# A change to a kernel

A Trainium2 kernel in raw Bass. Each change is traced through the code before it is run; then its result is given, and at the end why.

## The inputs

The reference program's inputs, by name, type and shape:

~~~text
L0_attn_x: float32 [8, 512, 128]
L0_attn_Wq: float32 [128, 1024]
L0_attn_bq: float32 [1024]
L0_attn_Wk: float32 [128, 64]
L0_attn_bk: float32 [64]
L0_attn_Wv: float32 [128, 64]
L0_attn_bv: float32 [64]
L0_attn_Wo: float32 [1024, 128]
L0_attn_bo: float32 [128]
L0_ffn_gate_w: float32 [128, 8]
L0_ffn_gate_b: float32 [8]
L0_ffn_w1: float32 [8, 128, 128]
L0_ffn_b1: float32 [8, 128]
L0_ffn_w2: float32 [8, 128, 128]
L0_ffn_b2: float32 [8, 128]
L0_ffn_w3: float32 [8, 128, 128]
L0_ffn_b3: float32 [8, 128]
~~~

## The kernel

This version passes the check below. Parts that the changes do not touch are left out, as marked.

~~~python
from contextlib import ExitStack
import concourse.bass as bass
from concourse import mybir
F32 = mybir.dt.float32
F32R = mybir.dt.float32r
ALU = mybir.AluOpType
ACT = mybir.ActivationFunctionType
AX = mybir.AxisListType
P = 128
EPS = 1e-5
def wait(engine, semaphore, value):
    if isinstance(value, int) and value <= 0:
        return
    engine.wait_ge(semaphore, value)
def at(start, count=1):
    return slice(start, start + count) if isinstance(start, int) else bass.ds(start, count)
def macaron_kernel(nc, x, Wq, bq, Wk, bk, Wv, bv, Wo, bo, gate_w, gate_b, w1, b1, w2, b2, w3, b3, out):
    B, S, D = x.shape
    E = gate_w.shape[1]
    DK = Wk.shape[1]
    H = Wq.shape[1] // DK
    TPB = S // P
    NT = B * TPB
    NCH = H * DK // P
    SLOT = 32
    GROUPS = B // TPB
    QUADS = H // TPB
    HPQ = H // QUADS
    STEPS = HPQ * TPB
    SCALE = float(DK) ** -0.5
    assert D == P and E == 8 and DK == 64 and TPB == 4 and HPQ == 4
    with ExitStack() as ctx:
        def sb(name, shape, dt=F32):
            return ctx.enter_context(nc.sbuf_tensor(name, shape, dt))
        def bank(name):
            return ctx.enter_context(nc.psum_tensor(name, [P, 512], F32))
        def sem(name):
            return ctx.enter_context(nc.semaphore(name))
        xs = sb("xs", [P, NT, D])
        ident = sb("ident", [P, P])
        ones = sb("ones", [P, P])
        whi = sb("whi", [P, 3, E, P], F32R)
        wlo = sb("wlo", [P, 3, E, P], F32R)
        wqhi = sb("wqhi", [P, H * DK], F32R)
        wqlo = sb("wqlo", [P, H * DK], F32R)
        gws = sb("gws", [P, SLOT])
        wks = sb("wks", [P, 2 * DK])
        wvs = sb("wvs", [P, DK])
        wos = sb("wos", [P, NCH, D])
        R_B1, R_B2, R_B3, R_BQ, R_BO, R_BK, ROWS = 0, E, 2 * E, 3 * E, 3 * E + NCH, 3 * E + NCH + 1, 3 * E + NCH + 2
        bcol = sb("bcol", [P, ROWS])
# ... lines 52 to 54 left out
        prio = sb("prio", [P, E])
        stats = sb("stats", [P, NT, 6])
        mean = sb("mean", [P, NT])
        mdif = sb("mdif", [P, NT])
        var = sb("var", [P, NT])
        sq = sb("sq", [P, NT])
# ... lines 61 to 67 stand in the diff
        gst = sb("gst", [P, GROUPS, 4])
        tm = sb("tm", [P, NT])
        indp = sb("indp", [P, NT, SLOT])
        picksT = sb("picksT", [P, 2, B, P])
        indT, wT = (picksT[:, u] for u in range(2))
        t1 = xn[:, :, :, :].rearrange("p u j d -> p u (j d)")
        t2 = sb("t2", [P, 2, S])
        wraw = [picksT[:, 0, :, :].rearrange("p b t -> p (b t)"), picksT[:, 1, :, :].rearrange("p b t -> p (b t)"),
                t2[:, :, :].rearrange("p u s -> p (u s)"), wos[:, :, :].rearrange("p c n -> p (c n)")]
        vacc = sb("vacc", [P, E, B])
# ... lines 78 to 84 stand in the diff
        wp = wb1[:, 3:5, :].rearrange("p u s -> p (u s)").rearrange("p (t e) -> p t e", e=SLOT)
        def small(k):
            return wb1[:, 5 + k // 2, 256 * (k % 2):256 * (k % 2 + 1)].rearrange("p (t e) -> p t e", e=E)
        pt, ta, tb, oh1, oh2, wtok = (small(k) for k in range(6))
        brow = wb1[0:ROWS, 4, 0:P]
        QA = sb("QA", [P, QUADS, HPQ, S], F32R)
# ... lines 91 to 97 left out
        mT = KBn_mT[DK:DK + STEPS, 0:P]
        Vh = sb("Vh", [P, TPB, 3, DK], F32R)
# ... lines 100 to 106 stand in the diff
        xaT = t1[:, 1, :]
# ... lines 108 to 110 left out
        zc = t2[0:HPQ * 16, 0, TPB * DK:TPB * DK + S // 16]
        rc = t2[0:HPQ * 16, 0, TPB * DK + S // 16:TPB * DK + 2 * S // 16]
# ... lines 113 to 128 stand in the diff
        s_id0 = sem("ident_zeroed")
        s_id = sem("ident_ready")
        s_bt = sem("bias_transposed")
        s_bc = sem("bias_columns")
        s_nb3 = sem("negated_b3")
        s_stats = sem("token_stats")
        s_ln = sem("ln_chain")
        s_var = sem("variance_ready")
        s_std = sem("std_ready")
        def ffn_sems(f):
            names = ("xn_done", "xn_transposed", "xnT_ready", "logits_done", "gate_chain", "logits_biased",
# ... lines 140 to 146 stand in the diff
        s_axn = sem("a_xn_done")
        s_x0f, s_x0d = sem("x0_filled"), sem("x0_drained")
        s_x1f, s_x1d = sem("x1_filled"), sem("x1_drained")
        s_khi = sem("k_high")
# ... lines 151 to 155 left out
        s_st, s_exp, s_pv = sem("scoresT_done"), sem("exp_done"), sem("pv_done")
        s_xal = sem("xa_low")
        s_lop, s_lod = sem("exp_low_by_pool"), sem("exp_low_by_dve")
        s_oz = sem("head_taken")
# ... lines 160 to 165 stand in the diff
        def x0_use(b, idx):
            return X0_START + X0_PER_B * b + idx
        def x1_use(b, idx):
            return X1_PER_B * b + idx
        def x0_of_q(b, i, ch):
# ... lines 171 to 182 stand in the diff
            first, last = (isinstance(b, int) and b == e for e in (0, B - 1))
# ... lines 184 to 190 left out
        X1_ALL = X1_PER_B * B
        LAG = 3
# ... lines 193 to 225 left out
        def before(b, i, n, steps):
# ... lines 227 to 232 stand in the diff
                body(b, True, True)
            body(B - 1, True, False)
        @block.sync
# ... lines 236 to 248 stand in the diff
            for j in range(TPB):
                sp.dma_start(gbc[SLOT * j:SLOT * j + E, :], gate_b.rearrange("(e c) -> e c", c=1)).then_inc(s_gb, 16)
            for k, a in enumerate((w1, w2, w3)):
                sp.dma_start(wraw[k].rearrange("p (e o) -> p e o", e=E), a.rearrange("e d o -> d e o")).then_inc(s_wf, 16)
# ... lines 253 to 257 left out
            def weights_out(f):
                s = F[f]
                sp.wait_ge(s["wT_ready"], 2)
# ... lines 261 to 269 stand in the diff
                load_wb(0, 0)
                sp.wait_ge(s["wb_loaded"], 16)
                sp.wait_ge(s["wsum_done"], 1)
# ... lines 273 to 281 left out
            def send_sums(b, i):
# ... lines 283 to 290 left out
                wait(sp, s_rc, g + 1)
                sp.dma_start(rzd[i % 2].rearrange("u h (q r) -> (u h q) r", q=16), rc).then_inc(s_rzd, 16)
                wait(sp, s_rzd, 16 * (g + 1))
# ... lines 294 to 299 stand in the diff
                        if i:
# ... lines 301 to 317 left out
        def _(pool):
# ... lines 319 to 327 left out
            def exp_low(b, i, n):
                N = STEPS * (QUADS * b + i) + n
                pool.wait_ge(s_exp, N + 1)
                pool.tensor_tensor(Pl[:, n % PD, :], PT[:, n % PD, :], Ph[:, n % PD, :].bitcast(F32), ALU.subtract
                                   ).then_inc(s_lop, 1)
# ... lines 333 to 349 stand in the diff
                    pool.wait_ge(s["h2_high"], m + 1)
                    pool.tensor_tensor(h2l[:, e % 2, :], t2[:, e % 2, :], h2h[:, e % 2, :].bitcast(F32), ALU.subtract
                                       ).then_inc(s["h2_ready"], 1)
                def body(b):
                    for e in range(E):
# ... lines 355 to 362 stand in the diff
                def body(b, has_prev, has_next):
                    for i in range(QUADS):
                        for n in range(STEPS):
                            if n % TPB != TPB - 1:
                                exp_low(b, i, n)
                            for stage, arg in side_steps(i, n, has_prev, has_next):
                                if stage == "q_copy":
                                    q_copy(b + arg[0], *arg[1:])
# ... lines 371 to 379 stand in the diff
        @block.tensor
# ... lines 381 to 417 stand in the diff
                        q = b % TPB
                        mm = pe.transpose(banks[b // TPB][:, P * q:P * (q + 1)],
# ... lines 420 to 424 left out
            def experts(f):
# ... lines 426 to 434 left out
                def layer2(e, m):
                    pe.wait_ge(s["h1_ready"], m + 1)
                    wait(pe, s["relu2_done"], m - 1)
                    product(psP[e % 2][:, :], 1, e, h1h[:, e % 2, :], h1l[:, e % 2, :]).then_inc(s["l2_done"], 1)
                def layer3(e, m):
                    pe.wait_ge(s["h2_ready"], m + 1)
# ... lines 441 to 447 stand in the diff
                layer1(0, 0, 0)
# ... lines 449 to 465 left out
            def update(f):
                s = F[f]
                pe.wait_ge(s["v_ready"], 1)
                pe.wait_ge(s["wsum_done"], 1)
# ... lines 470 to 477 stand in the diff
                wait(pe, s_x1d, x1_of_xt(b))
# ... lines 479 to 485 left out
            def v_proj(b):
                wait(pe, s_x0d, x0_of_v(b))
                for j in range(TPB):
                    mm = pe.matmul(X0[:, DK * j:DK * (j + 1)], xaT[:, P * j:P * (j + 1)], wvs[:, :], start=True, stop=True)
                mm.then_inc(s_x0f, 1)
            def q_proj(b, i, ch):
                c = 2 * i + ch
                wait(pe, s_x0d, x0_of_q(b, i, ch))
                if ch == 0:
                    pe.wait_ge(s_xal, b + 1)
                cols = slice(P * c, P * (c + 1))
                pe.matmul(X0[:, :], wqhi[:, cols], XA[:, 0, :], start=True, stop=False)
                pe.matmul(X0[:, :], wqhi[:, cols], XA[:, 1, :], start=False, stop=False)
# ... lines 499 to 506 stand in the diff
# ... lines 507 to 526 left out
            def weigh(b, i, n):
# ... lines 528 to 541 left out
                pe.matmul(ps, vh, Pl[:, n % PD, :], start=False, stop=(t == TPB - 1)).then_inc(s_pv, 1)
# ... lines 543 to 549 stand in the diff
                    mm.then_inc(s_x1f, 1)
            def y_back(b):
                wait(pe, s_x1d, x1_of_yt(b))
                for j in range(TPB):
# ... lines 554 to 571 stand in the diff
                            late = before(b, i, n, LAG) if n >= LAG or i or has_prev else None
# ... lines 573 to 592 left out
                            if late and n:
                                weigh(*late)
# ... lines 595 to 605 stand in the diff
# ... lines 606 to 608 left out
# ... lines 609 to 638 stand in the diff
# ... lines 639 to 698 left out
            def take_head(b, i, h):
                act.wait_ge(s_pv, TPB * (H * b + HPQ * i + h + 1))
                wait(act, s_sc, QUADS * b + i - 1)
                act.copy(OZ[:, HPQ * (i % 2) + h, :], psO[h % 2][:, :]).then_inc(s_oz, 1)
# ... lines 703 to 713 stand in the diff
                        for n in range(STEPS):
# ... lines 715 to 724 left out
                            if n % TPB == LAG and (n > LAG or i or has_prev):
# ... lines 726 to 739 stand in the diff
        def _(dve):
# ... lines 741 to 754 left out
            def ln_link(ins):
                ln_count[0] += 1
                ins.then_inc(s_ln, 1)
                dve.wait_ge(s_ln, ln_count[0])
            def tile_stats(b):
                for j in range(TPB):
# ... lines 761 to 826 stand in the diff
                                    ).then_inc(s["indT_ready"], 1)
                dve.wait_ge(s["picks_transposed"], 2 * GROUPS + 1)
                dve.tensor_reduce(wsum[:, :], psX[0][:, 0:NT * E].rearrange("p (t e) -> p e t", e=E), AX.X, ALU.add
# ... lines 830 to 835 stand in the diff
# ... lines 836 to 860 left out
            def update(f):
                s = F[f]
                count = [0]
                def link(ins):
                    count[0] += 1
                    ins.then_inc(s["v_chain"], 1)
                    dve.wait_ge(s["v_chain"], count[0])
# ... lines 868 to 873 left out
                dve.tensor_scalar(vrep[:, :, 0:E], vv[:, 0:1, :].to_broadcast([P, TPB, E]), 0.5, None, ALU.mult
                                  ).then_inc(s["v_ready"], 1)
                dve.wait_ge(s["v_transposed"], 1)
# ... lines 877 to 891 stand in the diff
                    t = at(TPB * b + j)
                    ins = dve.tensor_scalar(xn[:, 0, j, :], xs[:, t, :].rearrange("p o d -> p (o d)"), mean[:, t], rstd[:, t],
# ... lines 894 to 899 left out
            def v_bias(b):
                wait(dve, s_x0f, x0_of_v(b) + 1)
                wait(dve, s_vsw, b)
                dve.tensor_tensor(Vn, X0[:, 0:TPB * DK].rearrange("p (j d) -> p j d", j=TPB),
                                  bvb[:, :].unsqueeze(1).to_broadcast([P, TPB, DK]), ALU.add).then_inc(s_x0d, 1)
            def q_low(b, i, ch, r):
                c = 2 * i + ch
                wait(dve, s_qhi, 2 * (QUADS * b + i) + ch + 1)
                rows = slice(DK * r, DK * (r + 1))
                ins = dve.scalar_tensor_tensor(out=QA[DK:2 * DK, i, 2 * ch + r, :], in0=X0[rows, :],
                                               scalar=bcol[rows, R_BQ + c:R_BQ + c + 1], in1=QA[0:DK, i, 2 * ch + r, :],
                                               op0=ALU.add, op1=ALU.subtract)
                if r == 1:
                    ins.then_inc(s_x0d, 1)
# ... lines 914 to 920 left out
            def switch_keys(b):
                wait(dve, s_st, H * TPB * b)
                wait(dve, s_x0d, x0_of_k(b) + 1)
                dve.tensor_copy(KA[:, :], KAn[:, :])
                dve.tensor_copy(KB[0:DK, :], KBn).then_inc(s_ksw, 1)
# ... lines 926 to 935 left out
            def exp_low(b, i, n):
                g = QUADS * b + i
                dve.wait_ge(s_exp, STEPS * g + n + 1)
                dve.tensor_tensor(Pl[:, n % PD, :], PT[:, n % PD, :], Ph[:, n % PD, :].bitcast(F32), ALU.subtract
                                  ).then_inc(s_lod, 1)
            def reciprocals(b, i):
                g = QUADS * b + i
                wait(dve, s_zc, 16 * HPQ * (g + 1))
                wait(dve, s_rzd, 16 * g)
                dve.reciprocal(rc, zc).then_inc(s_rc, 1)
            def scale(b, i, par):
# ... lines 947 to 955 left out
                if par == 1:
                    ins.then_inc(s_sc, 1)
            def add_y(b):
                wait(dve, s_x1f, x1_of_yt(b) + 1)
# ... lines 960 to 980 stand in the diff
# ... lines 981 to 984 left out
                            for stage, arg in side_steps(i, n, has_prev, has_next):
# ... lines 986 to 1003 left out
                                elif stage == "max_row":
                                    max_turned(nb, ni)
                                    if i == 1 and has_prev:
                                        tile_stats(b - 1)
# ... lines 1008 to 1032 stand in the diff
_INS = ["L0_attn_x", "L0_attn_Wq", "L0_attn_bq", "L0_attn_Wk", "L0_attn_bk", "L0_attn_Wv", "L0_attn_bv", "L0_attn_Wo",
# ... lines 1034 to 1051 left out
~~~

## The check

Each version is built for the chip and then run in the instruction-level simulator with its race detector on. The run must end, and the outputs must be finite and agree with the reference within bounds. A version can fail by a data race, a semaphore race, a deadlock, NaN or inf, wrong values, a read of memory that it has not written, or a refusal by the build. The simulator fills memory that was never written with NaN and refuses most reads of bytes that still belong to an earlier tile.

## Change 1, to the kernel above

~~~diff
--- before.py
+++ after.py
@@ -61,7 +61,6 @@
         std = sb("std", [P, NT])
         rstd = sb("rstd", [P, NT])
         xn = sb("xn", [P, 2, TPB, D])
-        xnT = sb("xnT", [P, B, S])
         wb0 = sb("wb_even", [P, E, S], F32R)
         wb1 = sb("wb_odd", [P, E, S])
         wbs = (wb0[:, :, :].bitcast(F32), wb1[:, :, :])
@@ -78,7 +77,7 @@
         wsum = sb("wsum", [P, E])
         vv = sb("vv", [P, 2, E])
         vrep = sb("vrep", [P, TPB, SLOT])
-        VB = xn[:, 0, :, :]
+        VB = xn[:, 1, :, :]
         wd = nc.dram_tensor("wd", [E, B, TPB, P], F32, kind="Internal").ap()
         prs = wb1[:, 0:GROUPS, :]
         lgs = wb1[:, 2, :]
@@ -100,7 +99,7 @@
         Vl = sb("Vl", [P, TPB, 3, DK], F32R)
         mx = sb("mx", [P, 2, STEPS])
         rzd = nc.dram_tensor("rzd", [2, 2, 2, S], F32, kind="Internal").ap()
-        OT = xnT
+        OT = sb("OT_xnT", [P, NCH, S])
         PT = picksT[:, :, :, :].rearrange("p u b t -> p (u b t)").rearrange("p (n s) -> p n s", s=S)
         PD = 4
         Ph, Pl = wb0[:, 0:PD, :], wb0[:, PD:2 * PD, :]
@@ -113,16 +112,20 @@
         OZ = wb1
         xh = QB[:, 0:2, :, :].rearrange("p u h s -> p (u h) s")
         xl = QB[:, 2:4, :, :].rearrange("p u h s -> p (u h) s")
+        def xnT(f, b):
+            return PT[:, b % PD, :] if f else OT[:, b, :]
         h1h, h1l, h2h, h2l = (QA[:, k, 0:2, :] for k in range(4))
         psS = [bank("psS0"), bank("psS1")]
         psP = [bank("psP0"), bank("psP1")]
         psO = [bank("psO0"), bank("psO1")]
         X0, X1 = psX = [bank("psX0"), bank("psX1")]
+        update_banks = psS + psP + psO
         s_x = [sem(f"x_loaded{b}") for b in range(B)]
         s_wf = sem("split_weights_loaded")
         s_wh = sem("weights_high")
         s_wl = sem("weights_low")
         s_wa = sem("attn_weights_loaded")
+        s_wo = sem("Wo_loaded")
         s_rows = sem("bias_rows_loaded")
         s_gb = sem("gate_bias_loaded")
         s_zero = sem("zeroed")
@@ -140,7 +143,7 @@
                      "gate_exp", "probs_ready", "probs_transposed", "picked", "picks_transposed", "indT_ready",
                      "wT_ready", "wsum_done", "wd_written", "wb_loaded", "l1_done", "l2_done", "l3_done",
                      "relu1_done", "relu2_done", "l3_bank_free", "h1_high", "h1_ready", "h2_high", "h2_ready",
-                     "x_low", "pads_zeroed", "v_chain", "v_ready", "v_transposed",
+                     "x_low", "v_chain", "v_ready", "v_transposed",
                      "VB_ready", "update_done", "x_updated")
             return {n: sem(f"f{f}_{n}") for n in names}
         F = [ffn_sems(0), ffn_sems(1)]
@@ -160,6 +163,8 @@
         s_zc, s_rc, s_rzd, s_rzb = sem("sums_spread"), sem("reciprocals"), sem("reciprocals_written"), sem("reciprocals_back")
         s_sc = sem("quad_scaled")
         s_out = sem("out_written")
+        s_pads = sem("pads_zeroed")
+        s_u, s_uc = sem("update_added"), sem("update_copied")
         block = ctx.enter_context(nc.Block())
         X0_START, X0_PER_B = 6, 10
         X1_PER_B = 7
@@ -171,12 +176,12 @@
             if i >= 2:
                 return x0_use(b, 2 * (i - 2) + ch)
             if isinstance(b, int) and b == 0:
-                return 2 + 2 * i + ch
+                return 1 + 3 * i + ch
             return x0_use(b - 1, 6 + 2 * i + ch)
         def x0_of_k(b):
             return 0 if isinstance(b, int) and b == 0 else x0_use(b - 1, 4)
         def x0_of_v(b):
-            return 1 if isinstance(b, int) and b == 0 else x0_use(b - 1, 5)
+            return 3 if isinstance(b, int) and b == 0 else x0_use(b - 1, 5)
         def x1_of_xt(b):
             return 0 if isinstance(b, int) and b == 0 else x1_use(b - 1, 3)
         def x1_of_mt(b, i):
@@ -227,6 +232,21 @@
             if n >= steps:
                 return b, i, n - steps
             return (b, i - 1, n - steps + STEPS) if i else (b - 1, QUADS - 1, n - steps + STEPS)
+        def gate_steps(f):
+            part = [("stats", b) for b in range(TPB)]
+            if f == 0:
+                return (part + [("moments", 0), ("root", 0)] + [("turn", b) for b in range(TPB)] +
+                        [("stats", b) for b in range(TPB, B)] + [("moments", 1), ("root", 1)] +
+                        [("turn", TPB), ("turn", TPB + 1), ("weights", 0), ("bias", 0), ("turn", TPB + 2),
+                         ("turn", TPB + 3), ("exp", 0), ("weights", 1), ("bias", 1), ("exp", 1),
+                         ("weights", 2), ("probs", 0), ("probs", 1), ("choose", (0, GROUPS))])
+            return ([("moments", 4), ("end_exp_low", None), ("root", 4), ("end_weigh", None), ("end_head", None)] +
+                    [("turn", 0), ("out", (0, 1, 2)), ("turn", 1), ("turn", 2), ("reciprocals", None)] +
+                    [("turn", b) for b in range(3, B - 1)] +
+                    [("bias", 0), ("scale", 0), ("scale", 1), ("out", (3,)), ("exp", 0), ("y_bias", None), ("probs", 0), ("y_back", None), ("add_y", None),
+                     ("stats", B - 1), ("moments", 5), ("root", 5), ("turn", B - 1), ("choose", (0, 1)),
+                     ("bias", 1), ("exp", 1), ("probs", 1), ("choose", (1, 2))])
+        PARTS = [slice(0, NT // 2), slice(NT // 2, NT), slice(0, TPB), slice(TPB, NT), slice(0, NT - TPB), slice(NT - TPB, NT)]
         def bodies(engine, body):
             body(0, False, True)
             with engine.Fori(1, B - 1) as b:
@@ -236,13 +256,14 @@
         def _(sp):
             def load_x(b):
                 sp.dma_start(xs[:, TPB * b:TPB * (b + 1), :], x[b].rearrange("(j p) d -> p j d", p=P)).then_inc(s_x[b], 16)
-            load_x(0)
+            for b in range(TPB):
+                load_x(b)
             for r, a in ((R_B1, b1), (R_B2, b2), (R_B3, b3), (R_BQ, bq.rearrange("(c p) -> c p", p=P)),
                          (R_BO, bo.rearrange("(c p) -> c p", p=P))):
                 sp.dma_start(brow[r:r + a.shape[0], :], a).then_inc(s_rows, 16)
             for c in range(2):
                 sp.dma_start(brow[R_BK:R_BK + 1, DK * c:DK * (c + 1)], bk.rearrange("(c p) -> c p", p=DK)).then_inc(s_rows, 16)
-            for b in range(1, B):
+            for b in range(TPB, B):
                 load_x(b)
             sp.wait_ge(s_zero, 3)
             sp.dma_start(gws[:, 0:E], gate_w).then_inc(s_gb, 16)
@@ -261,9 +282,6 @@
                 for j in range(TPB):
                     sp.dma_start(wd[:, :, j, :], wT[SLOT * j:SLOT * j + E, :, :]).then_inc(s["wd_written"], 16)
                 sp.wait_ge(s["wd_written"], 16 * TPB)
-                if f == 0:
-                    sp.wait_ge(s_wl, 4)
-                    sp.dma_start(wos[:, :, :], Wo.rearrange("(c p) n -> p c n", p=P)).then_inc(s_wa, 16)
                 def load_wb(b, slot):
                     sp.dma_start(wbs[slot], wd[:, b, :, :].rearrange("e j p -> e (j p)").partition_broadcast(P)
                                  ).then_inc(s["wb_loaded"], 16)
@@ -294,6 +312,8 @@
                 for par in range(2):
                     sp.dma_start(rzb[DK * par:DK * (par + 1), :, :], rzd[i % 2, par].partition_broadcast(DK)).then_inc(s_rzb, 16)
             def attention():
+                sp.wait_ge(s_wl, 4)
+                sp.dma_start(wos[:, :, :], Wo.rearrange("(c p) n -> p c n", p=P)).then_inc(s_wo, 16)
                 place_max_row(0, 0)
                 def body(b, has_prev, has_next):
                     for i in range(QUADS):
@@ -333,17 +353,26 @@
             def xa_low(b):
                 wait(pool, s_x1d, x1_of_xt(b) + 1)
                 pool.tensor_tensor(XA[:, 1, :], xaT, XA[:, 0, :].bitcast(F32), ALU.subtract).then_inc(s_xal, 1)
-            def weights_low():
-                for k in range(4):
-                    pool.wait_ge(s_wh, k + 1)
-                    hi, lo = (wqhi[:, :], wqlo[:, :]) if k == 3 else (
-                        t[:, k, :, :].rearrange("p e o -> p (e o)") for t in (whi, wlo))
-                    pool.tensor_tensor(lo, wraw[k], hi.bitcast(F32), ALU.subtract).then_inc(s_wl, 1)
+            def weight_low(k):
+                pool.wait_ge(s_wh, k + 1)
+                hi, lo = (wqhi[:, :], wqlo[:, :]) if k == 3 else (
+                    t[:, k, :, :].rearrange("p e o -> p (e o)") for t in (whi, wlo))
+                pool.tensor_tensor(lo, wraw[k], hi.bitcast(F32), ALU.subtract).then_inc(s_wl, 1)
             def gate(f):
                 s = F[f]
-                for b in range(B):
-                    pool.wait_ge(s["xnT_ready"], b + 1)
-                    pool.tensor_tensor(xl[:, b, :], xnT[:, b, :], xh[:, b, :].bitcast(F32), ALU.subtract).then_inc(s["x_low"], 1)
+                for stage, arg in gate_steps(f):
+                    if stage == "turn":
+                        if f == 1 and arg == B - 1:
+                            pool.wait_ge(s_sc, QUADS * B)
+                            pads()
+                        pool.wait_ge(s["xnT_ready"], arg + 1)
+                        pool.tensor_tensor(xl[:, arg, :], xnT(f, arg), xh[:, arg, :].bitcast(F32), ALU.subtract
+                                           ).then_inc(s["x_low"], 1)
+                    elif stage == "weights":
+                        weight_low(arg)
+            def pads():
+                pool.memset(indp[:, :, :], 0.0)
+                pool.memset(wp, 0.0).then_inc(s_pads, 1)
             def experts(f):
                 s = F[f]
                 def split2(e, m):
@@ -355,8 +384,16 @@
                         split2(e, E * b + e)
                 with pool.Fori(0, B) as b:
                     body(b)
+            def add_update(b):
+                pool.wait_ge(s_uc, b)
+                xb = xs[:, TPB * b:TPB * (b + 1), :].rearrange("p j d -> p (j d)")
+                pool.tensor_tensor(xb, xb, wb1[:, b - 1, :], ALU.add).then_inc(s_u, 1)
             def attention():
+                for b in range(1, B - 2):
+                    add_update(b)
                 xa_low(0)
+                for b in range(B - 2, B):
+                    add_update(b)
                 for i in range(2):
                     for ch in range(2):
                         q_copy(0, i, ch)
@@ -371,9 +408,11 @@
                                 elif stage == "x_low":
                                     xa_low(b + 1)
                 bodies(pool, body)
+            pool.wait_ge(s_bt, 1)
+            pads()
             gate(0)
-            weights_low()
             experts(0)
+            weight_low(3)
             attention()
             gate(1)
             experts(1)
@@ -381,37 +420,52 @@
         def _(pe):
             pe.wait_ge(s_id, 1)
             pe.wait_ge(s_rows, 16 * 7)
-            pe.transpose(psX[0][:, 0:ROWS], brow[:, :], ident[0:ROWS, 0:ROWS]).then_inc(s_bt, 1)
+            pe.transpose(psP[0][:, 0:ROWS], brow[:, :], ident[0:ROWS, 0:ROWS]).then_inc(s_bt, 1)
             def gate(f):
                 s = F[f]
                 def turn_x(b):
                     pe.wait_ge(s["xn_done"], TPB * (b + 1))
                     wait(pe, s["xnT_ready"], b - 1)
                     for j in range(TPB):
-                        mm = pe.transpose(psX[b % 2][:, P * j:P * (j + 1)], xn[:, b % 2, j, :], ident[:, :])
+                        mm = pe.transpose(psS[b % 2][:, P * j:P * (j + 1)], xn[:, b % 2, j, :], ident[:, :])
                     mm.then_inc(s["xn_transposed"], 1)
                 def logits(b):
+                    if f == 0 and b == 0:
+                        pe.wait_ge(s_gb, 16 * (1 + TPB))
                     pe.wait_ge(s["xnT_ready"], b + 1)
                     q = b % TPB
-                    pe.matmul(psO[b // TPB][SLOT * q:SLOT * (q + 1), :], gws[:, :], xnT[:, b, :], start=True, stop=True
+                    pe.matmul(psO[b // TPB][SLOT * q:SLOT * (q + 1), :], gws[:, :], xnT(f, b), start=True, stop=True
                               ).then_inc(s["logits_done"], 1)
+                pending = None
+                for stage, arg in gate_steps(f):
+                    if stage == "turn":
+                        if f == 1 and arg == 0:
+                            pe.wait_ge(s_oz, H * B)
+                        turn_x(arg)
+                        if pending is not None:
+                            logits(pending)
+                        pending = arg
+                    elif pending is not None and stage in ("bias", "weights", "stats", "out", "reciprocals"):
+                        logits(pending)
+                        pending = None
+                    if stage == "probs":
+                        pe.wait_ge(s["probs_ready"], arg + 1)
+                        if f == 1 and arg == 1:
+                            pe.wait_ge(s_x1d, X1_ALL)
+                        for j in range(TPB):
+                            mm = pe.transpose(psX[arg][:, P * j:P * (j + 1)], prs[:, arg, P * j:P * (j + 1)], ident[:, :])
+                        mm.then_inc(s["probs_transposed"], 1)
+                    elif stage == "end_weigh":
+                        for n in range(STEPS - LAG, STEPS):
+                            weigh(B - 1, QUADS - 1, n)
+                    elif stage == "out":
+                        for k in arg:
+                            out_proj(B - 1, k)
+                    elif stage == "y_back":
+                        y_back(B - 1)
                 if f == 0:
                     pe.wait_ge(s_bc, 1)
-                    pe.wait_ge(s_gb, 16 * (1 + TPB))
-                else:
-                    pe.wait_ge(s_x1d, X1_ALL)
-                for b in range(B):
-                    turn_x(b)
-                    if b:
-                        logits(b - 1)
-                logits(B - 1)
-                for g in range(GROUPS):
-                    pe.wait_ge(s["probs_ready"], g + 1)
-                    if g == 0:
-                        pe.wait_ge(s["xnT_ready"], B)
-                    for j in range(TPB):
-                        mm = pe.transpose(psX[g][:, P * j:P * (j + 1)], prs[:, g, P * j:P * (j + 1)], ident[:, :])
-                    mm.then_inc(s["probs_transposed"], 1)
+                pe.wait_ge(s["xnT_ready"], B)
                 pe.wait_ge(s["picked"], 1)
                 for src, banks in ((indp, psS), (wp, psP)):
                     for b in range(B):
@@ -441,7 +495,7 @@
                     pe.wait_ge(s["l3_bank_free"], m + 1)
                     product(psO[e % 2][:, :], 2, e, h2h[:, e % 2, :], h2l[:, e % 2, :]).then_inc(s["l3_done"], 1)
                 if f == 0:
-                    pe.wait_ge(s_wl, 4)
+                    pe.wait_ge(s_wl, 3)
                 pe.wait_ge(s["x_low"], B)
                 pe.wait_ge(s["indT_ready"], GROUPS)
                 pe.wait_ge(s["wT_ready"], GROUPS)
@@ -470,8 +524,13 @@
                 pe.transpose(psX[0][:, 0:P], vrep[:, :, :].rearrange("p j e -> p (j e)"), ident[:, :]).then_inc(s["v_transposed"], 1)
                 pe.wait_ge(s["VB_ready"], 1)
                 for b in range(B):
-                    wait(pe, s["x_updated"], b - 1)
-                    pe.matmul(psS[b % 2][:, :], indT[:, b, :], VB[:, :, :].rearrange("p j d -> p (j d)"), start=True, stop=True
+                    bank = update_banks[b % len(update_banks)]
+                    if f == 0 and b >= len(update_banks):
+                        pe.wait_ge(s["x_updated"], 1)
+                        wait(pe, s_uc, b - len(update_banks))
+                    elif f == 1:
+                        wait(pe, s["x_updated"], b + 1 - len(update_banks))
+                    pe.matmul(bank[:, :], indT[:, b, :], VB.rearrange("p j d -> p (j d)"), start=True, stop=True
                               ).then_inc(s["update_done"], 1)
             def x_turn(b):
                 pe.wait_ge(s_axn, b + 1)
@@ -499,8 +558,9 @@
                 pe.matmul(X0[:, :], wqlo[:, cols], XA[:, 0, :], start=False, stop=True).then_inc(s_x0f, 1)
             def scores_for_max(b, i, k):
                 g = QUADS * b + i
+                if k in (0, STEPS // 2):
+                    wait(pe, s_x0d, x0_of_q(b, i, 2 * k // STEPS) + 1)
                 if k == 0:
-                    wait(pe, s_x0d, x0_of_q(b, i, 1) + 1)
                     if i == 0:
                         pe.wait_ge(s_khi, b + 1)
                 wait(pe, s_max, STEPS * g + k - 1)
@@ -543,7 +603,8 @@
             def out_proj(b, k):
                 if k == 0:
                     wait(pe, s_x1d, x1_of_op(b))
-                    pe.wait_ge(s_sc, QUADS * (b + 1))
+                    pe.wait_ge(s_wo, 16)
+                pe.wait_ge(s_sc, QUADS * b + k + 1)
                 for c in (2 * k, 2 * k + 1):
                     mm = pe.matmul(X1[:, :], wos[:, c, :], OT[:, c, :], start=(c == 0), stop=(c == NCH - 1))
                 if c == NCH - 1:
@@ -554,18 +615,22 @@
                     mm = pe.transpose(X1[:, P * j:P * (j + 1)], yT[:, P * j:P * (j + 1)], ident[:, :])
                 mm.then_inc(s_x1f, 1)
             def attention():
-                pe.wait_ge(F[0]["x_updated"], B)
-                pe.wait_ge(s_wa, 16 * 5)
+                pe.wait_ge(s_wa, 16 * 4)
+                pe.wait_ge(s_wl, 4)
                 x_turn(0)
                 k_proj(0)
-                v_proj(0)
                 q_proj(0, 0, 0)
-                q_proj(0, 0, 1)
+                pe.wait_ge(s_uc, B - 1)
                 for k in range(STEPS):
                     scores_for_max(0, 0, k)
-                    if k % 6 == 2 and k < 12:
-                        q_proj(0, 1, k // 6)
+                    if k == 2:
+                        q_proj(0, 0, 1)
+                    elif k == 9:
+                        v_proj(0)
+                    elif k == 11:
+                        q_proj(0, 1, 0)
                 turn_max(0, 0)
+                q_proj(0, 1, 1)
                 def body(b, has_prev, has_next):
                     for i in range(QUADS):
                         for n in range(STEPS):
@@ -595,11 +660,6 @@
                             if ("max_row", None) in stages:
                                 turn_max(nb, ni)
                 bodies(pe, body)
-                for n in range(STEPS - LAG, STEPS):
-                    weigh(B - 1, QUADS - 1, n)
-                for k in range(QUADS):
-                    out_proj(B - 1, k)
-                y_back(B - 1)
             gate(0)
             experts(0)
             update(0)
@@ -609,30 +669,42 @@
             update(1)
         @block.scalar
         def _(act):
-            act.wait_ge(s_bt, 1)
-            act.copy(bcol[:, :], psX[0][:, 0:ROWS]).then_inc(s_bc, 1)
-            def weights_high():
-                act.wait_ge(s_wf, 64)
-                for k in range(4):
-                    dst = wqhi[:, :] if k == 3 else whi[:, k, :, :].rearrange("p e o -> p (e o)")
-                    act.copy(dst, wraw[k]).then_inc(s_wh, 1)
+            def weight_high(k):
+                if k == 0:
+                    act.wait_ge(s_wf, 64)
+                dst = wqhi[:, :] if k == 3 else whi[:, k, :, :].rearrange("p e o -> p (e o)")
+                act.copy(dst, wraw[k]).then_inc(s_wh, 1)
             def root(k):
                 act.wait_ge(s_var, k + 1)
-                act.activation(std[:, :], var[:, :], ACT.Sqrt).then_inc(s_std, 1)
+                act.activation(std[:, PARTS[k]], var[:, PARTS[k]], ACT.Sqrt).then_inc(s_std, 1)
             def gate(f):
                 s = F[f]
-                for b in range(B):
-                    act.wait_ge(s["xn_transposed"], b + 1)
-                    act.copy(xh[:, b, :], psX[b % 2][:, :])
-                    act.copy(xnT[:, b, :], psX[b % 2][:, :]).then_inc(s["xnT_ready"], 1)
+                for stage, arg in gate_steps(f):
+                    if stage == "turn":
+                        act.wait_ge(s["xn_transposed"], arg + 1)
+                        if f == 1:
+                            wait(act, s["x_low"], arg - PD + 1)
+                            wait(act, s["logits_done"], arg - PD + 1)
+                        act.copy(xh[:, arg, :], psS[arg % 2][:, :])
+                        act.copy(xnT(f, arg), psS[arg % 2][:, :]).then_inc(s["xnT_ready"], 1)
+                    elif stage == "weights":
+                        weight_high(arg)
+                    elif stage == "root":
+                        root(arg)
+                    elif stage == "exp":
+                        act.wait_ge(s["logits_biased"], arg + 1)
+                        act.activation(prs[:, arg, :], lgs, ACT.Exp, bias=gst[:, arg, 0:1], accum_out=gst[:, arg, 1:2]
+                                       ).then_inc(s["gate_exp"], 1)
+                    elif stage == "end_head":
+                        take_head(B - 1, QUADS - 1, HPQ - 1)
+                    elif stage == "y_bias":
+                        y_bias(B - 1)
                 if f == 0:
-                    weights_high()
-                for g in range(GROUPS):
-                    act.wait_ge(s["logits_biased"], g + 1)
-                    act.activation(prs[:, g, :], lgs, ACT.Exp, bias=gst[:, g, 0:1], accum_out=gst[:, g, 1:2]
-                                   ).then_inc(s["gate_exp"], 1)
-                if f == 0:
+                    act.wait_ge(s_bt, 1)
+                    act.copy(bcol[:, :], psP[0][:, 0:ROWS]).then_inc(s_bc, 1)
                     act.wait_ge(s_wl, 2)
+                else:
+                    act.wait_ge(s["x_low"], B)
                 for g in range(GROUPS):
                     act.wait_ge(s["picks_transposed"], GROUPS + g + 1)
                     act.copy(wT[:, TPB * g:TPB * (g + 1), :].rearrange("p b t -> p (b t)"), psP[g][:, :]).then_inc(s["wT_ready"], 1)
@@ -703,11 +775,21 @@
             def y_bias(b):
                 wait(act, s_x1f, x1_of_op(b) + 1)
                 act.activation(yT, X1[:, :], ACT.Identity, bias=bcol[:, R_BO:R_BO + 1]).then_inc(s_x1d, 1)
+            def copy_update(b):
+                act.wait_ge(F[0]["update_done"], b + 1)
+                act.copy(wb1[:, b - 1, :], update_banks[b % len(update_banks)][:, :]).then_inc(s_uc, 1)
             def attention():
+                for b in range(1, TPB):
+                    copy_update(b)
+                root(2)
+                for b in range(TPB, B):
+                    copy_update(b)
                 x_turned(0)
                 k_high(0)
                 for i in range(2):
                     for ch in range(2):
+                        if i == 1 and ch == 1:
+                            root(3)
                         q_high(0, i, ch)
                 def body(b, has_prev, has_next):
                     for i in range(QUADS):
@@ -726,14 +808,10 @@
                                 hb, hi, hn = before(b, i, n, LAG + 1)
                                 take_head(hb, hi, hn // TPB)
                 bodies(act, body)
-                take_head(B - 1, QUADS - 1, HPQ - 1)
-                y_bias(B - 1)
-            root(0)
             gate(0)
             experts(0)
-            root(1)
+            weight_high(3)
             attention()
-            root(2)
             gate(1)
             experts(1)
         @block.vector
@@ -761,66 +839,107 @@
                     ins = dve.bn_stats(stats[:, at(TPB * b + j), :].rearrange("p o k -> p (o k)"),
                                        xs[:, at(TPB * b + j), :].rearrange("p o d -> p (o d)"))
                 return ins
-            def finish_stats(k):
-                dve.wait_ge(s_stats, k + 1)
-                ln_link(dve.tensor_tensor(mean[:, :], stats[:, :, 1], stats[:, :, 4], ALU.add))
-                ln_link(dve.tensor_tensor(mdif[:, :], stats[:, :, 1], stats[:, :, 4], ALU.subtract))
-                ln_link(dve.tensor_tensor(var[:, :], stats[:, :, 2], stats[:, :, 5], ALU.add))
-                ln_link(dve.tensor_tensor(sq[:, :], mdif[:, :], mdif[:, :], ALU.mult))
-                ln_link(dve.tensor_scalar(var[:, :], var[:, :], 1.0 / D, EPS, ALU.mult, ALU.add))
-                ln_link(dve.tensor_scalar(mean[:, :], mean[:, :], 0.5, None, ALU.mult))
-                dve.scalar_tensor_tensor(out=var[:, :], in0=sq[:, :], scalar=0.25, in1=var[:, :], op0=ALU.mult, op1=ALU.add
+            def moments(k):
+                t = PARTS[k]
+                ln_link(dve.tensor_tensor(mean[:, t], stats[:, t, 1], stats[:, t, 4], ALU.add))
+                ln_link(dve.tensor_tensor(mdif[:, t], stats[:, t, 1], stats[:, t, 4], ALU.subtract))
+                ln_link(dve.tensor_tensor(var[:, t], stats[:, t, 2], stats[:, t, 5], ALU.add))
+                ln_link(dve.tensor_tensor(sq[:, t], mdif[:, t], mdif[:, t], ALU.mult))
+                ln_link(dve.tensor_scalar(var[:, t], var[:, t], 1.0 / D, EPS, ALU.mult, ALU.add))
+                ln_link(dve.tensor_scalar(mean[:, t], mean[:, t], 0.5, None, ALU.mult))
+                dve.scalar_tensor_tensor(out=var[:, t], in0=sq[:, t], scalar=0.25, in1=var[:, t], op0=ALU.mult, op1=ALU.add
                                          ).then_inc(s_var, 1)
+            def invert(k):
                 dve.wait_ge(s_std, k + 1)
-                ln_link(dve.reciprocal(rstd[:, :], std[:, :]))
+                ln_link(dve.reciprocal(rstd[:, PARTS[k]], std[:, PARTS[k]]))
             def gate(f):
                 s = F[f]
-                for b in range(B):
+                count = [0]
+                def link(ins):
+                    count[0] += 1
+                    ins.then_inc(s["gate_chain"], 1)
+                    dve.wait_ge(s["gate_chain"], count[0])
+                def normal(b):
                     wait(dve, s["xn_transposed"], b - 1)
                     for j in range(TPB):
                         t = TPB * b + j
                         dve.tensor_scalar(xn[:, b % 2, j, :], xs[:, t, :], mean[:, t:t + 1], rstd[:, t:t + 1],
                                           ALU.subtract, ALU.mult).then_inc(s["xn_done"], 1)
-                count = [0]
-                def link(ins):
-                    count[0] += 1
-                    ins.then_inc(s["gate_chain"], 1)
-                    dve.wait_ge(s["gate_chain"], count[0])
-                dve.memset(indp[:, :, :], 0.0)
-                link(dve.memset(wp, 0.0))
-                if f == 0:
-                    dve.wait_ge(s_gb, 16 * (1 + TPB))
-                for g in range(GROUPS):
+                def bias(g):
                     dve.wait_ge(s["logits_done"], TPB * (g + 1))
                     wait(dve, s["gate_exp"], g)
+                    if f == 0 and g == 0:
+                        dve.wait_ge(s_gb, 16 * (1 + TPB))
                     link(dve.tensor_scalar(lgs, psO[g][:, :], gbc[:, 0:1], None, ALU.add))
                     dve.tensor_reduce(gst[:, g, 0:1], lgs, AX.X, ALU.max, negate=True).then_inc(s["logits_biased"], 1)
+                def probs(g):
                     dve.wait_ge(s["gate_exp"], g + 1)
                     link(dve.reciprocal(gst[:, g, 2:3], gst[:, g, 1:2]))
                     dve.tensor_scalar(prs[:, g, :], prs[:, g, :], gst[:, g, 2:3], None, ALU.mult).then_inc(s["probs_ready"], 1)
-                for g in range(GROUPS):
-                    dve.wait_ge(s["probs_transposed"], g + 1)
-                    src = psX[g][:, :].rearrange("p (j b e) -> p b j e", j=TPB, b=TPB)[:, :, :, 0:E]
-                    dst = pt[:, TPB * TPB * g:TPB * TPB * (g + 1), :].rearrange("p (b j) e -> p b j e", b=TPB)
-                    for q in range(TPB):
-                        ins = dve.tensor_copy(dst[:, q], src[:, q])
+                def choose(g0, g1):
+                    n = TPB * TPB
+                    for g in range(g0, g1):
+                        dve.wait_ge(s["probs_transposed"], g + 1)
+                        src = psX[g][:, :].rearrange("p (j b e) -> p b j e", j=TPB, b=TPB)[:, :, :, 0:E]
+                        dst = pt[:, n * g:n * (g + 1), :].rearrange("p (b j) e -> p b j e", b=TPB)
+                        for q in range(TPB):
+                            ins = dve.tensor_copy(dst[:, q], src[:, q])
                     link(ins)
-                tmb = tm[:, :].unsqueeze(2).to_broadcast([P, NT, E])
-                prb = prio[:, :].unsqueeze(1).to_broadcast([P, NT, E])
-                for oh, left in ((oh1, pt), (oh2, tb)):
-                    link(dve.tensor_reduce(tm[:, :], left, AX.X, ALU.max))
-                    link(dve.tensor_tensor(ta, left, tmb, ALU.is_equal))
-                    link(dve.tensor_tensor(ta, ta, prb, ALU.mult))
-                    link(dve.tensor_reduce(tm[:, :], ta, AX.X, ALU.max))
-                    link(dve.tensor_tensor(oh, ta, tmb, ALU.is_equal))
-                    if oh is oh1:
-                        link(dve.scalar_tensor_tensor(out=tb, in0=oh, scalar=-2.0, in1=pt,
-                                                      op0=ALU.mult, op1=ALU.add))
-                link(dve.tensor_tensor(indp[:, :, 0:E], oh1, oh2, ALU.add))
-                link(dve.tensor_tensor(wtok[:, :, :], indp[:, :, 0:E], pt, ALU.mult))
-                dve.tensor_copy(wp[:, :, 0:E], wtok[:, :, :]).then_inc(s["picked"], 1)
+                    t = slice(n * g0, n * g1)
+                    tmb = tm[:, t].unsqueeze(2).to_broadcast([P, n * (g1 - g0), E])
+                    prb = prio[:, :].unsqueeze(1).to_broadcast([P, n * (g1 - g0), E])
+                    for oh, left in ((oh1, pt), (oh2, tb)):
+                        link(dve.tensor_reduce(tm[:, t], left[:, t, :], AX.X, ALU.max))
+                        link(dve.tensor_tensor(ta[:, t, :], left[:, t, :], tmb, ALU.is_equal))
+                        link(dve.tensor_tensor(ta[:, t, :], ta[:, t, :], prb, ALU.mult))
+                        link(dve.tensor_reduce(tm[:, t], ta[:, t, :], AX.X, ALU.max))
+                        link(dve.tensor_tensor(oh[:, t, :], ta[:, t, :], tmb, ALU.is_equal))
+                        if oh is oh1:
+                            link(dve.scalar_tensor_tensor(out=tb[:, t, :], in0=oh[:, t, :], scalar=-2.0, in1=pt[:, t, :],
+                                                          op0=ALU.mult, op1=ALU.add))
+                    if g0 == 0:
+                        dve.wait_ge(s_pads, f + 1)
+                    link(dve.tensor_tensor(indp[:, t, 0:E], oh1[:, t, :], oh2[:, t, :], ALU.add))
+                    link(dve.tensor_tensor(wtok[:, t, :], indp[:, t, 0:E], pt[:, t, :], ALU.mult))
+                    ins = dve.tensor_copy(wp[:, t, 0:E], wtok[:, t, :])
+                    if g1 == GROUPS:
+                        ins.then_inc(s["picked"], 1)
+                for stage, arg in gate_steps(f):
+                    if stage == "stats":
+                        if f == 0:
+                            dve.wait_ge(s_x[arg], 16)
+                        else:
+                            dve.wait_ge(s_x1d, X1_ALL)
+                        ins = tile_stats(arg)
+                    elif stage == "moments":
+                        if f == 0 or arg == 5:
+                            ins.then_inc(s_stats, 1)
+                            dve.wait_ge(s_stats, {0: 1, 1: 2, 5: 5}[arg])
+                        elif arg == 4:
+                            dve.wait_ge(s_lod, H * B - 1)
+                        moments(arg)
+                    elif stage == "root":
+                        invert(arg)
+                    elif stage == "turn":
+                        normal(arg)
+                    elif stage == "bias":
+                        bias(arg)
+                    elif stage == "probs":
+                        probs(arg)
+                    elif stage == "choose":
+                        choose(*arg)
+                    elif stage == "end_exp_low":
+                        exp_low(B - 1, QUADS - 1, STEPS - 1)
+                    elif stage == "reciprocals":
+                        reciprocals(B - 1, QUADS - 1)
+                    elif stage == "scale":
+                        scale(B - 1, QUADS - 1, arg)
+                    elif stage == "add_y":
+                        add_y(B - 1)
                 if f == 0:
                     dve.wait_ge(s_wl, 1)
+                else:
+                    dve.wait_ge(s["x_low"], B)
                 for g in range(GROUPS):
                     dve.wait_ge(s["picks_transposed"], g + 1)
                     dve.tensor_copy(indT[:, TPB * g:TPB * (g + 1), :].rearrange("p b t -> p (b t)"), psS[g][:, :]
@@ -830,6 +949,8 @@
                                   ).then_inc(s["wsum_done"], 1)
             def experts(f):
                 s = F[f]
+                if f == 0:
+                    dve.wait_ge(s_bc, 1)
                 dve.tensor_scalar(nb3[:, :], bcol[:, R_B3:R_B3 + E], -1.0, None, ALU.mult).then_inc(s["l3_bank_free"], 2)
                 dve.wait_ge(s["l3_bank_free"], 2)
                 def split1(e, m):
@@ -877,15 +998,10 @@
                 for j in range(TPB):
                     ins = dve.tensor_copy(VB[SLOT * j:SLOT * (j + 1), j, :], psX[0][SLOT * j:SLOT * (j + 1), 0:P])
                 ins.then_inc(s["VB_ready"], 1)
-                for b in range(B):
+                for b in range(1 if f == 0 else B):
                     dve.wait_ge(s["update_done"], b + 1)
                     xb = xs[:, TPB * b:TPB * (b + 1), :].rearrange("p j d -> p (j d)")
-                    dve.tensor_tensor(xb, xb, psS[b % 2][:, :], ALU.add).then_inc(s["x_updated"], 1)
-                    if f == 0:
-                        dve.wait_ge(s["x_updated"], b + 1)
-                        ins = tile_stats(b)
-                if f == 0:
-                    ins.then_inc(s_stats, 1)
+                    dve.tensor_tensor(xb, xb, update_banks[b % len(update_banks)][:, :], ALU.add).then_inc(s["x_updated"], 1)
             def x_normal(b):
                 wait(dve, s_x1f, 0 if isinstance(b, int) and b == 0 else x1_of_xt(b - 1) + 1)
                 for j in range(TPB):
@@ -960,21 +1076,45 @@
                 xb = xs[:, at(TPB * b, TPB), :]
                 dve.tensor_tensor(xb, xb, X1[:, :].rearrange("p (j d) -> p j d", j=TPB), ALU.add).then_inc(s_x1d, 1)
             def attention():
+                dve.wait_ge(F[0]["x_updated"], 1)
+                tile_stats(0).then_inc(s_stats, 1)
+                dve.wait_ge(s_stats, 3)
+                moments(2)
+                invert(2)
                 x_normal(0)
+                def updated_stats(b):
+                    dve.wait_ge(s_u, b)
+                    return tile_stats(b)
+                for b in range(1, TPB):
+                    updated_stats(b)
                 k_low(0)
-                v_bias(0)
-                for ch in range(2):
-                    for r in range(2):
-                        q_low(0, 0, ch, r)
+                updated_stats(TPB)
+                updated_stats(TPB + 1)
+                for r in range(2):
+                    q_low(0, 0, 0, r)
                 for k in range(STEPS):
                     row_max(0, 0, k)
-                    if k % 6 == 4 and k < 12:
+                    if k == 2:
+                        updated_stats(TPB + 2)
+                    elif k == 3:
                         for r in range(2):
-                            q_low(0, 1, k // 6, r)
-                    if k == 0:
-                        switch_keys(0)
-                        switch_values(0)
+                            q_low(0, 0, 1, r)
+                    elif k == 5:
+                        updated_stats(TPB + 3).then_inc(s_stats, 1)
+                    elif k == 6:
+                        dve.wait_ge(s_stats, 4)
+                        moments(3)
+                    elif k == 10:
+                        v_bias(0)
+                    elif k == 13:
+                        for r in range(2):
+                            q_low(0, 1, 0, r)
                 max_turned(0, 0)
+                switch_keys(0)
+                invert(3)
+                for r in range(2):
+                    q_low(0, 1, 1, r)
+                switch_values(0)
                 def body(b, has_prev, has_next):
                     for i in range(QUADS):
                         for n in range(STEPS):
@@ -1008,25 +1148,10 @@
                     if has_next:
                         switch_keys(b + 1)
                 bodies(dve, body)
-                exp_low(B - 1, QUADS - 1, STEPS - 1)
-                reciprocals(B - 1, QUADS - 1)
-                scale(B - 1, QUADS - 1, 0)
-                scale(B - 1, QUADS - 1, 1)
-                add_y(B - 1)
-                dve.wait_ge(s_x1d, X1_ALL)
-                tile_stats(B - 1).then_inc(s_stats, 1)
-            for b in range(B):
-                dve.wait_ge(s_x[b], 16)
-                ins = tile_stats(b)
-            ins.then_inc(s_stats, 1)
-            finish_stats(0)
-            dve.wait_ge(s_bc, 1)
             gate(0)
             experts(0)
             update(0)
-            finish_stats(1)
             attention()
-            finish_stats(2)
             gate(1)
             experts(1)
             update(1)
~~~

### Trace

1. The diff, in order.
 - `xnT` becomes a function: `OT[:, b, :]` for f=0, `PT[:, b % PD, :]` for f=1. The tensor becomes `OT_xnT`. `VB` moves to `xn[:, 1]`.
 - New names are `update_banks` (psS, psP, psO), `s_wo`, `s_pads`, `s_u` and `s_uc`.
 - `x0_of_q` and `x0_of_v` are renumbered for b=0. `gate_steps` and `PARTS` are added.
 - SP: order of x loads; `wos` load moved into attention.
 - Pool: `weight_low`, `pads`, `add_update`.
 - PE: bias transpose in psP[0], turns in psS, six update banks, a new attention prologue, and the end of attention placed in gate(1).
 - ACT: late `bcol`, `copy_update`, partial roots. DVE: partial moments, grouped `choose`, stats of updated tiles, tail inside gate(1).

2. Sizes. GROUPS=2 gives B=8. `h1h..h2l` index QA at 0..3 and X0_PER_B is 10, so QUADS=4, H=16, NCH=8, STEPS=16. `OT_xnT` [P,8,512] equals the removed `xnT` [P,8,512]; there is no SBUF growth. Semaphores grow by four and shrink by two.

3. Gate(0) start. Does `pads` destroy `brow`, which lies in wb1[:,4] under `wp`? Pool executes `pool.wait_ge(s_bt, 1)` first, so PE has already read it. The transposed rows stay in psP[0] until ACT copies `bcol`; PE waits `s_bc` 1 before the picks write psP. DVE takes `s_bc` in `experts` before `nb3`.

4. Gate(0) counters. Moments 0 and 1 wait `s_stats` 1 and 2; roots wait `s_var` 1 and 2. PE runs logits(3) at the first later "stats", logits(5) at weights 0 and logits(7) at weights 1. Bias 0 needs `logits_done` 4 and bias 1 needs 8, both earlier in PE order. Bias 1 waits `gate_exp` 1 before rewriting `lgs`. psS is reused by picks only after `xnT_ready` 8.

5. Raw weights. wraw[0] and wraw[1] are `indT` and `wT`; DVE waits `s_wl` 1 and ACT `s_wl` 2. wraw[2] is t2, overwritten by relu2; PE waits `s_wl` 3 before layer 1, which precedes relu2. wraw[3] is `wos`; SP waits `s_wl` 4 before its DMA, and `s_wl` 4 follows `s_wh` 4. PE waits `s_wl` 4 before q_proj and `s_wo` 16 before out_proj. `s_wa` loses exactly the load that moved, 5 to 4.

6. Update(0). Matmul b=0 goes to psS0, read by DVE; b=1..5 go to the next five banks, b=6 to psS0, b=7 to psS1. For b≥6 PE waits `x_updated` 1; b=7 adds `s_uc` 1. Both overwritten banks are drained. For f=1, b=6 waits 1 and b=7 waits 2, also right. Earlier users of psP and psO end before `v_ready`.

7. `copy_update(b)` writes wb1[:, b-1], slots 0..6; the last expert is finished because `update_done` follows `v_ready`. Pool adds after `s_uc` b, SBUF only, and DVE stats wait `s_u` b. Could take_head overwrite OZ=wb1 too early? Its `s_pv` needs Pl from Pool, whose exp_low comes after all seven adds in Pool order. The Trainium skill calls the Q7 queues FIFO per core and warns of cross-core reads; in each add every core is on its own partitions, and cross-engine consumers take semaphores.

8. VB shares xn[:,1] with `xaT`. Does x_turned(0) overwrite it under the update matmuls? ACT first completes copy_update(7), which waits `update_done` 8, so every read of VB is over. x_normal(0) writes only xn[:,0].

9. Attention prologue. X0 numbers are k=0, q00=1, q01=2, v=3, q10=4, q11=5, next 6 = X0_START. PE issues them before scores, after k=2, after 9, after 11 and after turn_max, in that order. DVE drains at the start, k=3, k=10, k=13 and the end. q10 needs `s_x0d` 4, from v_bias after row_max 10, whose scores are already issued. Scores k=8 wait `s_x0d` 3, given after row_max 3. The first scores need 2, thus k_low and q00. The wait on `s_uc` 7 guards the banks.

10. ACT root(3) stands before q_high(0,1,1) and needs `s_var` 4 from DVE k=6, which does not need that q_high. DVE k=13 needs q_high(0,1,0), before root(3). There is no cycle. `s_stats` reaches 3 then 4, as waited. PARTS[2] and PARTS[3] are disjoint, and invert(3) precedes x_normal(1). switch_keys(0) and switch_values(0) still precede the body.

11. Gate(1) start. Moments 4 cover tiles 0..6; the last of these stats came in b=7, i=1, and `s_lod` 127 belongs to a later DVE exp_low, with one of 128 left. Does ACT overwrite PT slots still read by exp_low? Turn 0 on PE follows weigh of n=13..15, which consume Pl from Pool and DVE. The wait `s_oz` 128 guards psO before logits. From turn 4 ACT waits `x_low` 1 and `logits_done` 1 for slot 0.

12. `lgs` and `prs` lie in wb1[:,0:3] while OZ is live. The last quad is i=3, slots 4..7; quad 2 in slots 0..3 is already scaled. `pads` covers slots 3 and 4 and waits `s_sc` 32. `choose(0,1)` writes slots 5..7 after DVE's scales and waits `s_pads` 2 before `indp`. OT remains untouched by turns because xnT is in PT. Before `indT` and `wT` overwrite PT, both engines wait `x_low` 8, and picks follow all logits on PE.

13. Gate(1) cycles. out(0,1,2) need `s_sc` 29..31, done in the body. out(3) needs 32: DVE bias 0 needs `logits_done` 4, reached with seven logits before out(3); then both scales. ACT exp 0 precedes y_bias; PE probs 0 precedes y_back; DVE probs 0 precedes add_y. Stats 7 waits X1_ALL, `s_stats` 5, root 5 waits `s_var` 6, then turn 7. logits(7) runs at bias 1. Probs 1 on psX[1] waits X1_ALL. No circle appears.

14. The homes of yT and rzb are in omitted lines, so their overlap with xn turns cannot be checked; nothing printed shows one. The riskiest new access is the gate(1) writing of PT and wb1 during the attention tail; PE order after end_weigh, `s_sc` 32 and the x_low waits close it. The forecast is a pass.

Verdict before the run: it passes the check (chance of passing: 82 in 100).

### Result

The version passed the check.

## Why change 1 passed

A near version failed with a data race:

~~~text
RaceCondition: Single-core race (core 0)
WRITE(picksT) without proper synchronization with prior op READ(picksT) which is Pool instruction #558, but this WRITE is only synchronized with Pool instructions through #557.
Prior Instruction I-979 :  PL TensorTensor wait:S[f1_xnT_ready]>=8 out=[dt.float32r@QB_set+7680:[[8192, 128], [1, 512]]] in=[dt.float32@picksT_set+1536:[[2048, 128], [1, 512]], dt.float32@QB_set+3584:[[8192, 128], [1, 512]]] op=AluOpType.subtract  update:S[f1_x_low]++1
Current Instruction I-6183 : ACT TensorCopy wait:S[f1_picks_transposed]>=4 out=[dt.float32@picksT_set+1536:[[2048, 128], [1, 512]]] in=[dt.float32@psP1_set:[[512, 128], [1, 512]]]  update:S[f1_wT_ready]++1
~~~

From that version to this one:

~~~diff
--- before.py
+++ after.py
@@ -704,4 +704,6 @@
                     act.copy(bcol[:, :], psP[0][:, 0:ROWS]).then_inc(s_bc, 1)
                     act.wait_ge(s_wl, 2)
+                else:
+                    act.wait_ge(s["x_low"], B)
                 for g in range(GROUPS):
                     act.wait_ge(s["picks_transposed"], GROUPS + g + 1)
@@ -937,4 +939,6 @@
                 if f == 0:
                     dve.wait_ge(s_wl, 1)
+                else:
+                    dve.wait_ge(s["x_low"], B)
                 for g in range(GROUPS):
                     dve.wait_ge(s["picks_transposed"], g + 1)
~~~

In the second gate, `xnT` is a four-slot ring in `PT`, which is the same `picksT` memory as `indT` and `wT`. Pool's subtraction for b=7 reads slot 7 % 4 = 3, from element 1536. ACT's second `wT` copy (g=1) writes `wT[:, 4:8]`, which starts at 1024 + 512 = 1536.

The picks prove that PE and DVE are done. PE has issued every `logits`, and `picked` follows DVE's `choose`. None of them waits for Pool's last subtraction: PE takes `s["x_low"]` only in `experts`. DVE's `dve.wait_ge(s_pads, f + 1)` covers Pool only through `pads()`, which runs before turn 7. That is the likely reason why the near run says Pool is synchronized through #557 and not #558. Its message names the pair: the Pool subtraction waiting `f1_xnT_ready` >= 8 and the ACT copy into `picksT_set+1536`.

The differing lines add `act.wait_ge(s["x_low"], B)` and the same wait on DVE. ACT's wait orders the named pair. The other three slots hold b=4, 5 and 6, read before `pads()` in Pool's order, so the chain through `s_pads` likely covers them already; the DVE wait alone was not run. The rule comes from the message: a write needs synchronization with the earlier read. For `xn` bank 1, the order is kept by `copy_update(7)` before `x_turned(0)`.

On a chip. No chip run of this version is shown, and a pass in the simulator leaves that open.

The trace in hindsight. The forecast was right. Step 12 decided it: "both engines wait x_low 8, and picks follow all logits on PE". It closes the reads by Pool and by PE, though it does not work out that only slot 3 was open.

Step 11 is false where it says "Moments 4 cover tiles 0..6": `PARTS[4]` is `slice(0, NT - TPB)`, with NT = 32 and TPB = 4, so tiles 0..27, which are batches 0..6.

Step 12's claim that quad 2 is already scaled rests on left-out lines, and step 14 leaves the homes of `yT` and `rzb` open. The pass settles both for the simulated run only.

To carry over. When a buffer becomes a ring inside memory that a later stage overwrites, list every reader of the last lap on each engine, and check that the overwriting engine waits on a semaphore raised after that reader's last read, here Pool's `x_low`.
